# A change to a kernel

A Trainium2 kernel in raw Bass. Each change is traced through the code before it is run; then its result is given, and at the end why.

## The inputs

The reference program's inputs, by name, type and shape:

~~~text
x: float32 [1, 512, 512]
ctx_1024: float32 [1, 8192, 512]
L0_xattn_Wq: float32 [512, 512]
L0_xattn_bq: float32 [512]
L0_xattn_Wk: float32 [512, 512]
L0_xattn_bk: float32 [512]
L0_xattn_Wv: float32 [512, 512]
L0_xattn_bv: float32 [512]
L0_xattn_Wo: float32 [512, 512]
L0_xattn_bo: float32 [512]
L0_attn_w_qkv: float32 [512, 1536]
L0_attn_proj_matrix: float32 [16, 32, 128]
L0_attn_w_out: float32 [512, 512]
L0_attn_b_out: float32 [512]
L0_ffn_W1: float32 [2048, 512]
L0_ffn_b1: float32 [2048]
L0_ffn_W2: float32 [512, 2048]
L0_ffn_b2: float32 [512]
~~~

## The kernel

This version passes the check below. Parts that the changes do not touch are left out, as marked.

~~~python
from contextlib import ExitStack
import concourse.bass as bass
from concourse import mybir
F32 = mybir.dt.float32
F16 = mybir.dt.float16
BF16 = mybir.dt.bfloat16
ALU = mybir.AluOpType
ACT = mybir.ActivationFunctionType
AXX = mybir.AxisListType.X
RMAX = bass.bass_isa.ReduceOp.max
P = 128
E = 512
S = 512
KEYS = 8192
H = 16
D = E // H
HG = P // D
G = H // HG
KC = E // P
QT = S // P
CH = 1024
NCH = KEYS // CH
KB = CH // P
HALF = CH // 512
STEPS = NCH * G
PAIR = 2 * G
ROWS = 3 * D
SHIFT_UNIT = 64.0
SCALE = float(D) ** -0.5
FEAT = 128
FF = 2048
FT = FF // P
MAGIC = 1.5 * 2.0 ** 23
EPS = 1e-5
MX = [("MX", j, qt, kk) for j in range(HG) for qt in range(QT) for kk in range(HALF)]
PLAN = [
    MX[0:3] + [("KP", 0)] + MX[3:5],
    MX[5:8] + [("KP", 1)] + MX[8:10],
    MX[10:14],
    MX[14:17] + [("VP", 0)] + MX[17:19],
    MX[19:23],
    MX[23:27],
    MX[27:32],
    [("MB",), ("VP", 1)],
]
MX_END = 6
POOL_BLOCKS = 5
DVE_BLOCKS = 2
RING_P = 4
PER_STEP = sum(len(x) for x in PLAN)
FIRST = ([("KP0", m, h) for m in range(2) for h in range(HALF)]
         + [("XT", kc) for kc in range(KC)]
         + [("QP", g) for g in range(G)]
         + [("VP0", b) for b in range(KB)]
         + MX + [("MB",)])
BASE = len(FIRST)
def step_items(n):
    keep = {"KP": n + 2 < STEPS, "VP": n // G + 1 < NCH, "MX": n + 1 < STEPS, "MB": n + 1 < STEPS}
    return [[x for x in row if keep[x[0]]] for row in PLAN]
def first_item(n):
    return BASE + sum(len(r) for m in range(n) for r in step_items(m))
def cross_attention(nc, sb, ps, sem, ctx, t):
    Wk = sb("Wk", [P, KC, E], F32)
    Wv = sb("Wv", [P, KC, E], F32)
    bq = sb("bq", [P, G], F32)
    bk = sb("bk", [P, G], F32)
    ctxT = [sb(f"ctxT{i}", [P, KC, CH], F32) for i in range(2)]
    V = [sb(f"V{i}", [P, KB, E], F32) for i in range(2)]
# ... lines 69 to 72 left out
    kf = sb("kf", [P, CH], F32)
    KH = sb("KH", [P, CH], F16)
    KL = sb("KL", [P, CH], F16)
    probs = sb("probs", [P, RING_P, HG, S], F32)
    psum = sb("probs_sum", [P, HG, S], F32)
    ones = sb("ones", [P, D], F32)
# ... lines 79 to 90 left out
    ident, acc, den = t["ident"], t["acc"], t["den"]
    xn = probs[:, 0, :, :]
    xnT = probs[:, 1, :, :]
    qf = probs[:, 2, 0, :]
    QH = probs[:, 2, 1, :].bitcast(F16)[:, 0:S]
    QL = probs[:, 2, 1, :].bitcast(F16)[:, S:2 * S]
    scores = [ps(f"scores{i}", [P, 2, S], F32) for i in range(2)]
    numer = ps("numer", [P, S], F32)
    denom = ps("denom", [P, S], F32)
    ring = [ps(f"ring{i}", [P, 512], F32) for i in range(2)]
    loaded = {k: sem(f"loaded_{k}") for k in ("x", "wk", "wq", "wv", "b")}
    ctx_loaded = [sem(f"ctx_loaded{i}") for i in range(2)]
    pool_setup = sem("pool_setup")
    ring_full = [sem(f"ring_full{i}") for i in range(2)]
    ring_free = [sem(f"ring_free{i}") for i in range(2)]
    norm = sem("norm")
    std_ready = sem("std_ready")
    xn_ready = sem("xn_ready")
    q_split = sem("q_split")
    q_packed = sem("q_packed")
    k_split = sem("k_split")
    k_packed = [sem(f"k_packed{g}") for g in range(G)]
# ... lines 113 to 117 left out
    mrep_ready = sem("mrep_ready")
    drop_ready = sem("drop_ready")
    alpha_ready = sem("alpha_ready")
    row_loaded = [sem(f"row_loaded{i}") for i in range(2)]
    scaled = sem("scaled")
    merged = sem("merged")
    den_merged = sem("den_merged")
    pool_added = sem("pool_added")
    dve_added = sem("dve_added")
    def slot(k):
        return k % 2
    def use(k, i, more=0):
        return k // 2 + more + (PER_STEP * PAIR // 2) * i
    def items_of(engine_does, s, n, i):
        k = first_item(s)
        for b, row in enumerate(step_items(s if n is None else n)):
            for it in row:
                if it[0] in engine_does:
                    yield b, it, k
                k += 1
    def item_index(s, *item):
        if s is None:
            return FIRST.index(item)
        return first_item(s) + [it for row in step_items(s) for it in row].index(item)
    def loop(eng, body):
        turns = (NCH - 2) // 2
        with eng.Fori(0, turns) as i:
            for s in range(PAIR):
                body(s, i)
        for s in range(PAIR * turns, STEPS):
            body(s, 0)
    block = ctx.enter_context(nc.Block())
    @block.sync
    def _(sp):
        ctx_view = t["ctxT"].rearrange("(k p) n -> p k n", p=P)
        def pack_k(g):
            for j in range(HG):
                rows = slice(D * j, D * (j + 1))
                sp.dma_start(Kpack[g][0:D, j, :], KH[rows, :]).then_inc(k_packed[g], 16)
                sp.dma_start(Kpack[g][D:2 * D, j, :], KL[rows, :]).then_inc(k_packed[g], 16)
                sp.dma_start(Kpack[g][2 * D:3 * D, j, :], KH[rows, :]).then_inc(k_packed[g], 16)
        def shift_row(m_g, m_p, m_par):
            sp.dma_start(Qpack[ROWS:ROWS + 1, m_g * HG:(m_g + 1) * HG, :],
                         mq[m_p][0:P:D, m_g, :]).then_inc(row_loaded[m_par], 16)
        sp.dma_start(ctxT[0][:, :, :], ctx_view[:, :, 0:CH]).then_inc(ctx_loaded[0], 16)
        sp.dma_start(ctxT[1][:, :, :], ctx_view[:, :, CH:2 * CH]).then_inc(ctx_loaded[1], 16)
        for m in range(2):
            sp.wait_ge(k_split, m + 1)
            pack_k(m)
        for g in range(G):
            sp.wait_ge(q_split, g + 1)
            for j in range(HG):
                h, rows = g * HG + j, slice(D * j, D * (j + 1))
                sp.dma_start(Qpack[0:D, h, :], QH[rows, :]).then_inc(q_packed, 16)
                sp.dma_start(Qpack[D:2 * D, h, :], QH[rows, :]).then_inc(q_packed, 16)
                sp.dma_start(Qpack[2 * D:3 * D, h, :], QL[rows, :]).then_inc(q_packed, 16)
        k = item_index(None, "MB")
        sp.wait_ge(ring_free[slot(k)], use(k, 0, 2))
        shift_row(0, 0, 0)
        def step(s, i):
            g, c = s % G, s // G
            if s + 2 < STEPS:
                sp.wait_ge(k_split, s + 3 + PAIR * i)
                pack_k((s + 2) % G)
            if g == 2 and c + 2 < NCH:
                dst = ctxT[c % 2]
                cols = bass.ds(CH * (c + 2) + 2 * CH * i, CH)
                sp.dma_start(dst[:, :, :], ctx_view[:, :, cols]).then_inc(ctx_loaded[c % 2], 16)
            if s + 1 < STEPS:
                m = s + 1
                k = item_index(s, "MB")
                sp.wait_ge(ring_free[slot(k)], use(k, i, 2))
                shift_row(m % G, (m // G) % 2, m % 2)
        loop(sp, step)
    @block.gpsimd
    def _(pool):
        for name, w in (("wk", Wk), ("wq", Wq), ("wv", Wv)):
            pool.dma_start(w[:, :, :], t[name].rearrange("(k p) n -> p k n", p=P)).then_inc(loaded[name], 16)
        pool.memset(ident[:, :], 0.0).then_inc(pool_setup, 1)
        pool.wait_ge(pool_setup, 1)
        pool.affine_select(out=ident[:, :], in_=ident[:, :], compare_op=ALU.not_equal, fill=1.0,
                           base=0, pattern=[[-1, P]], channel_multiplier=1).then_inc(pool_setup, 1)
        def split_k(items, i):
            for k in items:
                pool.wait_ge(ring_free[slot(k)], use(k, i, 2))
            pool.tensor_tensor(KL[:, :], kf[:, :], KH[:, :], ALU.subtract).then_inc(k_split, 1)
        pool.sem_inc(pool_added, POOL_BLOCKS - 1)
        split_k([item_index(None, "KP0", 0, half) for half in range(HALF)], 0)
        split_k([item_index(None, "KP0", 1, half) for half in range(HALF)], 0)
        def step(s, i):
            g, c = s % G, s // G
            pool.wait_ge(alpha_ready, s + 1 + PAIR * i)
            pool.wait_ge(merged, s + 1 + PAIR * i)
            pool.tensor_tensor(acc[:, g, :], acc[:, g, :], alpha[s % 2][:, :], ALU.mult).then_inc(scaled, 1)
            pool.wait_ge(den_merged, s + 1 + PAIR * i)
            pool.tensor_tensor(den[:, g, :], den[:, g, :], alpha[s % 2][:, :], ALU.mult).then_inc(scaled, 1)
            for b in range(1, POOL_BLOCKS):
                for half in range(2):
                    pool.wait_ge(probs_ready[half], KB * s + b + 2 + KB * PAIR * i)
                first = probs[:, 0, :, :] if b == 1 else psum[:, :, :]
                if b > 1:
                    pool.wait_ge(pool_added, (POOL_BLOCKS - 1) * (s + 1) + b - 1 + (POOL_BLOCKS - 1) * PAIR * i)
                pool.tensor_tensor(psum[:, :, :], first, probs[:, b % RING_P, :, :], ALU.add).then_inc(pool_added, 1)
                if b == 2 and s + 2 < STEPS:
                    split_k([item_index(s, "KP", half) for half in range(HALF)], i)
        loop(pool, step)
    @block.scalar
    def _(act):
        act.dma_start(x[:, :, :], t["x_in"].rearrange("(q p) n -> p q n", p=P)).then_inc(loaded["x"], 16)
        act.dma_start(bq[:, :], t["bq"]).then_inc(loaded["b"], 16)
        act.dma_start(bk[:, :], t["bk"]).then_inc(loaded["b"], 16)
        act.sem_inc(probs_ready[0], 1)
        act.sem_inc(probs_ready[1], 1)
        def free(instr, k):
            return instr.then_inc(ring_free[slot(k)], 1)
        def k_out(g, half, k, i):
            act.wait_ge(ring_full[slot(k)], use(k, i, 1))
            cols = slice(512 * half, 512 * (half + 1))
            act.activation(kf[:, cols], ring[slot(k)][:, :], ACT.Identity, bias=bk[:, g:g + 1])
            free(act.activation(KH[:, cols], ring[slot(k)][:, :], ACT.Identity, bias=bk[:, g:g + 1]), k)
        act.wait_ge(loaded["b"], 32)
        k = 0
        for it in FIRST:
            if it[0] == "KP0":
                _, m, half = it
                if m > 0:
                    act.wait_ge(k_packed[m - 1], 16 * 3 * HG)
                k_out(m, half, k, 0)
                if (m, half) == (1, HALF - 1):
                    act.wait_ge(norm, 2)
                    act.activation(std[:, :], mv[:, :, 1], ACT.Sqrt, bias=eps[:, 0:1]).then_inc(std_ready, 1)
            elif it[0] == "QP":
                g = it[1]
                if g > 0:
                    act.wait_ge(q_split, g)
                act.wait_ge(ring_full[slot(k)], use(k, 0, 1))
                free(act.activation(qf, ring[slot(k)][:, :], ACT.Identity, bias=bq[:, g:g + 1]), k)
            elif it[0] == "VP0":
                act.wait_ge(ring_full[slot(k)], use(k, 0, 1))
                free(act.activation(V[0][:, it[1], :], ring[slot(k)][:, :], ACT.Copy), k)
            k += 1
        act.wait_ge(drop_ready, 1)
        act.activation(alpha[0][:, :], drop[0][:, :], ACT.Exp, scale=SHIFT_UNIT * SCALE).then_inc(alpha_ready, 1)
        def step(s, i):
            g, c = s % G, s // G
            work = {}
            k = first_item(s)
            for b, row in enumerate(step_items(s)):
                for it in row:
                    if it[0] in ("KP", "VP"):
                        work.setdefault(b, []).append((it, k))
                    k += 1
            for b in range(KB):
                for half in range(2):
                    act.wait_ge(scores_ready[half], KB * s + b + 1 + KB * PAIR * i)
                    if half == 0:
                        act.wait_ge(probs_used, KB * s + b + 1 + KB * PAIR * i)
                        before = (b - RING_P) % KB
                        if before < POOL_BLOCKS:
                            of_this = max(before, 1) if b >= RING_P else 0
                            act.wait_ge(pool_added, (POOL_BLOCKS - 1) * (s + 1 + PAIR * i) + of_this)
                        elif before < POOL_BLOCKS + DVE_BLOCKS:
                            act.wait_ge(dve_added, DVE_BLOCKS * s + before - POOL_BLOCKS + 1 + DVE_BLOCKS * PAIR * i)
                    act.activation(probs[:, b % RING_P, 2 * half:2 * half + 2, :], scores[half][:, :, :], ACT.Exp,
                                   scale=SCALE).then_inc(probs_ready[half], 1)
                for it, k in work.get(b, ()):
                    if it[0] == "KP":
                        if it[1] == 0:
                            m = s + 1
                            act.wait_ge(k_packed[m % G], 16 * 3 * HG * (m // G + 1) + 2 * 16 * 3 * HG * i)
                        k_out((s + 2) % G, it[1], k, i)
                    else:
                        act.wait_ge(ring_full[slot(k)], use(k, i, 1))
                        free(act.activation(V[(c + 1) % 2][:, 2 * g + it[1], :], ring[slot(k)][:, :], ACT.Copy), k)
            if s + 1 < STEPS:
                act.wait_ge(drop_ready, s + 2 + PAIR * i)
                act.wait_ge(scaled, 2 * (s + 1) + 2 * PAIR * i)
                act.activation(alpha[(s + 1) % 2][:, :], drop[(s + 1) % 2][:, :], ACT.Exp,
                               scale=SHIFT_UNIT * SCALE).then_inc(alpha_ready, 1)
        loop(act, step)
    @block.vector
    def _(dve):
        dve.memset(ones[:, :], 1.0)
        for g in range(G):
            dve.memset(Kpack[g][ROWS:ROWS + 1, :, :], SHIFT_UNIT)
        dve.memset(eps[:, :], EPS).then_inc(norm, 1)
        dve.memset(acc[:, :, :], 0.0)
        dve.memset(den[:, :, :], 0.0)
        dve.memset(rmax[:, :, :], -3.0e38)
        dve.memset(mq[1][:, :, :], 60000.0).then_inc(merged, 1)
        dve.sem_inc(den_merged, 1)
        dve.sem_inc(dve_added, DVE_BLOCKS)
        dve.wait_ge(loaded["x"], 16)
        for q in range(QT):
            dve.bn_stats(stats[:, q, :], x[:, q, :]).then_inc(max_chain, 1)
        dve.wait_ge(max_chain, QT)
        for q in range(QT):
# ... lines 315 to 323 left out
        chain = [QT + 1]
        def free(instr, k):
            return instr.then_inc(ring_free[slot(k)], 1)
        def max_part(it, k, i):
            _, j, qt, kk = it
            dve.wait_ge(ring_full[slot(k)], use(k, i, 1))
            free(dve.reduce_max(maxp[:, j * QT + qt, kk:kk + 1], ring[slot(k)][:, :], axis=AXX), k)
        def running_max(g, k_last, i, turn):
            dve.wait_ge(ring_free[slot(k_last)], use(k_last, i, 2))
            dve.wait_ge(ring_free[slot(k_last - 1)], use(k_last - 1, i, 2))
            dve.reduce_max(cmax[:, :], maxp[:, :, :], axis=AXX).then_inc(max_parts, 1)
            dve.wait_ge(max_parts, 2 * turn + 1 + 2 * PAIR * i)
            dve.tensor_tensor(rmax[:, g, :], rmax[:, g, :], cmax[:, :], ALU.max).then_inc(max_parts, 1)
            dve.wait_ge(max_parts, 2 * turn + 2 + 2 * PAIR * i)
            spread = rmax[:, g, :].rearrange("p (j q) -> p q j", j=HG).unsqueeze(3).broadcast_to([P, QT, HG, D])
            dve.tensor_copy(mrep[:, :, :, :], spread).then_inc(mrep_ready, 1)
        def shift(m_g, m_p, m_par, k, i, turn):
            dve.wait_ge(ring_full[slot(k)], use(k, i, 1))
            free(dve.tensor_scalar(mq[m_p][:, m_g, :], ring[slot(k)][:, :], -1.0 / SHIFT_UNIT, None, ALU.mult), k)
            dve.wait_ge(ring_free[slot(k)], use(k, i, 2))
            if turn is not None:
                dve.wait_ge(alpha_ready, turn + PAIR * i)
            dve.tensor_tensor(drop[m_par][:, :], mq[m_p][:, m_g, :], mq[1 - m_p][:, m_g, :],
                              ALU.subtract).then_inc(drop_ready, 1)
        for k, it in enumerate(FIRST):
            if it[0] == "XT":
                dve.wait_ge(ring_full[slot(k)], use(k, 0, 1))
                free(dve.tensor_copy(xnT[:, it[1], :], ring[slot(k)][:, :]), k)
            elif it[0] == "QP":
                dve.wait_ge(ring_free[slot(k)], use(k, 0, 2))
                if it[1] > 0:
                    dve.wait_ge(q_packed, 16 * 3 * HG * it[1])
# ... lines 356 to 359 left out
            elif it[0] == "MX":
                max_part(it, k, 0)
                k_last = k
            elif it[0] == "MB":
                running_max(0, k_last, 0, 0)
                dve.wait_ge(q_packed, 16 * 3 * H)
                shift(0, 0, 0, k, 0, None)
        def step(s, i):
            g, c = s % G, s // G
            m = s + 1
            k = first_item(s)
            k_last = None
            for b, row in enumerate(step_items(s)):
                for it in row:
                    if it[0] == "MX":
                        max_part(it, k, i)
                        k_last = k
                    elif it[0] == "MB":
                        shift(m % G, (m // G) % 2, m % 2, k, i, s + 1)
                    k += 1
                if b == MX_END and k_last is not None:
                    running_max(m % G, k_last, i, m)
                if b == KB - 1:
                    for d in range(DVE_BLOCKS):
                        bb = POOL_BLOCKS + d
                        if d == 0:
                            dve.wait_ge(pool_added, (POOL_BLOCKS - 1) * (s + 2 + PAIR * i))
                        else:
                            dve.wait_ge(dve_added, DVE_BLOCKS * (s + 1 + PAIR * i) + d)
                        for half in range(2):
                            dve.wait_ge(probs_ready[half], KB * s + bb + 2 + KB * PAIR * i)
                        dve.tensor_tensor(psum[:, :, :], psum[:, :, :], probs[:, bb % RING_P, :, :],
                                          ALU.add).then_inc(dve_added, 1)
            dve.wait_ge(probs_used, KB * (s + 1) + RING_P + KB * PAIR * i)
            dve.wait_ge(scaled, 2 * (s + 1) + 2 * PAIR * i)
            dve.tensor_tensor(acc[:, g, :], acc[:, g, :], numer[:, :], ALU.add).then_inc(merged, 1)
            dve.tensor_tensor(den[:, g, :], den[:, g, :], denom[:, :], ALU.add).then_inc(den_merged, 1)
        loop(dve, step)
    @block.tensor
    def _(pe):
        pe.sem_inc(ring_free[0], 1)
        pe.sem_inc(ring_free[1], 1)
        pe.sem_inc(probs_used, RING_P)
        def claim(k, i):
            pe.wait_ge(ring_free[slot(k)], use(k, i, 1))
            return ring[slot(k)]
        def full(instr, k):
            instr.then_inc(ring_full[slot(k)], 1)
        def k_product(g, src, half, k, i):
            out = claim(k, i)
            for kc in range(KC):
                ins = pe.matmul(out[:, :], Wk[:, kc, g * P:(g + 1) * P], src[:, kc, 512 * half:512 * (half + 1)],
                                start=kc == 0, stop=kc == KC - 1)
            full(ins, k)
        def v_product(src, kb, k, i):
            out = claim(k, i)
            for kc in range(KC):
                ins = pe.matmul(out[:, :], src[:, kc, kb * P:(kb + 1) * P], Wv[:, kc, :],
                                start=kc == 0, stop=kc == KC - 1)
            full(ins, k)
        def max_product(g, it, k, i):
            _, j, qt, kk = it
            out = claim(k, i)
            full(pe.matmul(out[:, :], Qpack[0:ROWS, g * HG + j, qt * P:(qt + 1) * P],
                           Kpack[g][0:ROWS, j, 512 * kk:512 * (kk + 1)], start=True, stop=True), k)
        def max_rows(k, i, turn):
            pe.wait_ge(mrep_ready, turn + PAIR * i)
            out = claim(k, i)
            for qt in range(QT):
                ins = pe.matmul(out[:, qt * P:(qt + 1) * P], mrep[:, qt, :, :].rearrange("p j r -> p (j r)"),
                                ident[:, :], start=True, stop=True)
            full(ins, k)
        pe.wait_ge(loaded["wk"], 16)
        pe.wait_ge(ctx_loaded[0], 16)
        for k, it in enumerate(FIRST):
            if it[0] == "KP0":
# ... lines 436 to 444 left out
            elif it[0] == "QP":
                if it[1] == 0:
                    pe.wait_ge(loaded["wq"], 16)
                    pe.wait_ge(ring_free[slot(k - 1)], use(k - 1, 0, 2))
                    pe.wait_ge(ring_free[slot(k - 2)], use(k - 2, 0, 2))
                out = claim(k, 0)
                for kc in range(KC):
# ... lines 452 to 458 left out
            elif it[0] == "MX":
                if it[1:] == (0, 0, 0):
                    pe.wait_ge(q_packed, 16 * 3 * H)
                    pe.wait_ge(k_packed[0], 16 * 3 * HG)
                max_product(0, it, k, 0)
            else:
                max_rows(k, 0, 1)
        def spread_sum(tile, start, stop):
            for j in range(HG):
                ins = pe.matmul(denom[D * j:D * (j + 1), :], ones[:, :], tile[:, j, :], start=start, stop=stop)
            return ins
        def weigh(s, b, i):
            c, g = s // G, s % G
            for half in range(2):
                pe.wait_ge(probs_ready[half], KB * s + b + 2 + KB * PAIR * i)
            if b == 0:
                pe.wait_ge(merged, s + 1 + PAIR * i)
            for j in range(HG):
                h = g * HG + j
                ins = pe.matmul(numer[D * j:D * (j + 1), :], V[c % 2][:, b, h * D:(h + 1) * D],
                                probs[:, b % RING_P, j, :], start=b == 0, stop=b == KB - 1)
            if b == KB - 1:
                pe.wait_ge(den_merged, s + 1 + PAIR * i)
                spread_sum(probs[:, b % RING_P, :, :], True, False)
                pe.wait_ge(dve_added, DVE_BLOCKS * (s + 2 + PAIR * i))
                ins = spread_sum(psum[:, :, :], False, True)
            ins.then_inc(probs_used, 1)
        def step(s, i):
            c, g = s // G, s % G
            m, m2 = s + 1, s + 2
            pe.wait_ge(row_loaded[s % 2], 16 * (s // 2 + 1) + 16 * (PAIR // 2) * i)
            def item(it, k):
                if it[0] == "KP":
                    m2c = m2 // G
                    if it[1] == 0:
                        pe.wait_ge(ctx_loaded[m2c % 2], 16 * (m2c // 2 + 1) + 16 * i)
                    k_product(m2 % G, ctxT[m2c % 2], it[1], k, i)
                elif it[0] == "VP":
                    if it[1] == 0:
                        pe.wait_ge(ctx_loaded[(c + 1) % 2], 16 * ((c + 1) // 2 + 1) + 16 * i)
                    v_product(ctxT[(c + 1) % 2], 2 * g + it[1], k, i)
                elif it[0] == "MX":
                    if it[1:] == (0, 0, 0):
                        pe.wait_ge(k_packed[m % G], 16 * 3 * HG * (m // G + 1) + 2 * 16 * 3 * HG * i)
                    max_product(m % G, it, k, i)
                else:
                    max_rows(k, i, s + 2)
            k = first_item(s)
            for b, row in enumerate(step_items(s)):
                todo = list(zip(row, range(k, k + len(row))))
                k += len(row)
                for half in range(2):
                    pe.wait_ge(probs_ready[half], KB * s + b + 1 + KB * PAIR * i)
                    for jj in range(2):
                        j = 2 * half + jj
                        ins = pe.matmul(scores[half][:, jj, :], Kpack[g][0:ROWS + 1, j, b * P:(b + 1) * P],
                                        Qpack[0:ROWS + 1, g * HG + j, :], start=True, stop=True)
                    ins.then_inc(scores_ready[half], 1)
                    if todo and todo[0][0][0] == "MX":
                        item(*todo.pop(0))
                if b > 0:
                    weigh(s, b - 1, i)
                while todo:
                    item(*todo.pop(0))
            weigh(s, KB - 1, i)
        loop(pe, step)
def tokens(nc, sb, ps, sem, ctx, t):
    x = sb("x", [P, QT, E], F32)
    ident, acc, den, eps = t["ident"], t["acc"], t["den"], t["eps"]
    Wo = sb("Wo", [P, G, E], F32)
    Wqkv = sb("Wqkv", [P, KC, 3 * E], F32)
    proj = sb("proj", [P, G, FEAT], F32)
    Wout = sb("Wout", [P, G, E], F32)
# ... lines 532 to 608 left out
    def _(sp):
        sp.dma_start(x[:, :, :], t["x_in"].rearrange("(q p) n -> p q n", p=P)).then_inc(w_loaded["x"], 16)
        sp.dma_start(bv[:, :], t["bv"]).then_inc(w_loaded["bv"], 16)
        sp.dma_start(Wo[:, :, :], t["wo"].rearrange("(k p) n -> p k n", p=P)).then_inc(w_loaded["wo"], 16)
        sp.dma_start(bo[:, :], t["bo"].partition_broadcast(P)).then_inc(w_loaded["bo"], 16)
        sp.dma_start(Wqkv[:, :, :], t["wqkv"].rearrange("(k p) n -> p k n", p=P)).then_inc(w_loaded["wqkv"], 16)
        sp.dma_start(proj[:, :, :], t["proj"].rearrange("(g j) d f -> (j d) g f", j=HG)).then_inc(w_loaded["proj"], 16)
        sp.dma_start(W1[:, :, :], t["w1T"].rearrange("(k p) n -> p k n", p=P)).then_inc(w_loaded["w1"], 16)
        sp.dma_start(W2[:, :, :], t["w2T"].rearrange("(k p) n -> p k n", p=P)).then_inc(w_loaded["w2"], 16)
        sp.dma_start(Wout[:, :, :], t["wout"].rearrange("(k p) n -> p k n", p=P)).then_inc(w_loaded["wout"], 16)
        sp.dma_start(bout[:, :], t["bout"].partition_broadcast(P)).then_inc(w_loaded["bout"], 16)
        sp.dma_start(b1[:, :], t["b1"]).then_inc(w_loaded["b1"], 16)
        sp.dma_start(b2[:, :], t["b2"].partition_broadcast(P)).then_inc(w_loaded["b2"], 16)
        out_view = t["out"].rearrange("(q p) n -> p q n", p=P)
        for q in range(QT):
            sp.wait_ge(out_ready, q + 1)
            sp.dma_start(out_view[:, q, :], xn[:, q, :]).then_inc(stored, 16)
        sp.wait_ge(stored, 16 * QT)
    @block.gpsimd
    def _(pool):
        pool.wait_ge(w_loaded["x"], 16)
        pool.wait_ge(w_loaded["bo"], 16)
        for q in range(QT):
            ins = pool.tensor_tensor(x[:, q, :], x[:, q, :], bo[:, :], ALU.add)
        ins.then_inc(xb_ready, 1)
        pool.tensor_copy(identb[:, :], ident[:, :])
        pool.memset(vones[:, :, :, D:D + 1], 1.0).then_inc(w_step, 1)
        pool.wait_ge(w_abs, 2)
        pool.partition_all_reduce(wmax[:, 2:4], wmax[:, 0:2], P, RMAX).then_inc(w_all, 1)
        pool.wait_ge(w_scale, 1)
        n = 1
        for w, wq, inv, rows in ((W1, W1q, small[:, 2:3], KC), (W2, W2q, small[:, 3:4], FT)):
            width = 8192 // rows
            for r in range(0, rows, rows // 4):
                v = w[:, r:r + rows // 4, :]
                pool.tensor_scalar(v, v, inv, MAGIC, ALU.mult, ALU.add).then_inc(w_step, 1)
                pool.wait_ge(w_step, n + 1)
                pool.tensor_scalar(v, v, MAGIC - 127.0, MAGIC + 127.0, ALU.max, ALU.min).then_inc(w_step, 1)
                pool.wait_ge(w_step, n + 2)
                n += 2
                pool.tensor_scalar(wq[:, r:r + rows // 4, :], v, -MAGIC, None, ALU.add).then_inc(w_quant, 1)
        pool.wait_ge(w_loaded["bout"], 16)
        pool.wait_ge(x_new, 1)
        for q in range(QT):
            ins = pool.tensor_tensor(x[:, q, :], x[:, q, :], bout[:, :], ALU.add)
        ins.then_inc(xb_ready, 1)
        pool.wait_ge(y_range, 1)
        pool.partition_all_reduce(small[:, 6:8], small[:, 4:6], P, RMAX).then_inc(y_all, 1)
        pool.wait_ge(w_loaded["b2"], 16)
        pool.wait_ge(x_new, 2)
        for q in range(QT):
            ins = pool.tensor_tensor(x[:, q, :], x[:, q, :], b2[:, :], ALU.add)
        ins.then_inc(xb_ready, 1)
        pool.wait_ge(h_range, 1)
        pool.partition_all_reduce(small[:, 16:18], small[:, 14:16], P, RMAX).then_inc(h_all, 1)
    @block.scalar
    def _(act):
        act.wait_ge(stat_ready, 1)
        act.activation(std[:, :], mv[:, :, 1], ACT.Sqrt, bias=eps[:, 0:1]).then_inc(std_ready, 1)
        for k in range(3 * G):
            act.wait_ge(qkv_full, k + 1)
            src = bank[k % 4]
            if k < G:
                dst = qT[:, k, :]
            elif k < 2 * G:
                dst = kT[:, k - G, :]
            else:
                dst = vones[:, k - 2 * G, :, 0:D]
                src = src[:, :].rearrange("p (h d) -> p h d", d=D)
            act.activation(dst, src if k >= 2 * G else src[:, :], ACT.Copy).then_inc(qkv_out, 1)
        for hd in range(H):
            act.wait_ge(q_scores, hd + 1)
            if hd > 0:
                act.wait_ge(q_feats, hd)
            act.activation(feat[0], bank[0][:, :], ACT.Exp).then_inc(q_acts, 1)
            act.activation(feat[1], bank[0][:, :], ACT.Relu).then_inc(q_acts, 1)
            act.wait_ge(k_scores, hd + 1)
            if hd > 0:
                act.wait_ge(k_feats, hd)
            act.activation(feat[2], bank[1][:, :], ACT.Exp).then_inc(k_acts, 1)
            act.activation(feat[3], bank[1][:, :], ACT.Relu).then_inc(k_acts, 1)
        act.wait_ge(stat_ready, 2)
        act.activation(std[:, :], mv[:, :, 1], ACT.Sqrt, bias=eps[:, 0:1]).then_inc(std_ready, 1)
        act.wait_ge(w_loaded["b1"], 16)
        act.wait_ge(w_scale, 2)
        for f in range(FT):
            act.wait_ge(h_full, f + 1)
            act.activation(h[:, f // 4, (f % 4) * S:(f % 4 + 1) * S], bank[f % 4][:, :], ACT.Gelu,
                           bias=b1[:, f:f + 1], scale=small[:, 13:14]).then_inc(h_ready, 1)
    @block.vector
    def _(dve):
        chain = [0]
        def link(ins):
            chain[0] += 1
            ins.then_inc(own, 1)
            dve.wait_ge(own, chain[0])
# ... lines 705 to 717 left out
        def residual(turn):
            dve.wait_ge(xb_ready, turn)
            for q in range(QT):
                dve.wait_ge(proj_out, QT * (turn - 1) + q + 1)
                ins = dve.tensor_tensor(x[:, q, :], bank[4 + q][:, :], x[:, q, :], ALU.add)
            ins.then_inc(x_new, 1)
            dve.wait_ge(x_new, turn)
        def affine_scale(at, lohi, inv, scale, lo, hi):
            v = small
            link(dve.tensor_tensor(v[:, scale], v[:, at], v[:, lohi], ALU.add))
            link(dve.tensor_scalar(v[:, scale], v[:, scale], 1.0 / 255.0, 1e-8, ALU.mult, ALU.max))
            link(dve.reciprocal(v[:, inv], v[:, scale]))
            link(dve.tensor_tensor(v[:, lo], v[:, lohi], v[:, inv], ALU.mult))
            link(dve.tensor_scalar(v[:, lo], v[:, lo], MAGIC, MAGIC, ALU.add, ALU.subtract))
            link(dve.tensor_scalar(v[:, lo], v[:, lo], -128.0, None, ALU.add))
            link(dve.tensor_scalar(v[:, lo], v[:, lo], -128.0, 127.0, ALU.max, ALU.min))
            link(dve.tensor_scalar(v[:, hi], v[:, lo], -1.0, MAGIC + 127.0, ALU.mult, ALU.add))
            link(dve.tensor_scalar(v[:, lo], v[:, lo], -1.0, MAGIC - 128.0, ALU.mult, ALU.add))
# ... lines 736 to 743 left out
        for g in range(G):
            dve.tensor_scalar(zT[:, g, :], acc[:, g, :], bv[:, g:g + 1], None, ALU.add).then_inc(z_ready, 1)
        residual(1)
        norm(1, xn).then_inc(xn_ready, 1)
        for kc in range(KC):
            dve.wait_ge(turned, kc + 1)
            dve.tensor_copy(xnT[:, kc, :], bank[kc][:, :]).then_inc(xnT_ready, 1)
        for n, (k, w) in enumerate((("w1", W1), ("w2", W2))):
            dve.wait_ge(w_loaded[k], 16)
            dve.tensor_reduce(wmax[:, n:n + 1], w[:, :, :].rearrange("p a b -> p (a b)"), axis=AXX, op=ALU.max,
                              apply_absolute_value=True).then_inc(w_abs, 1)
        dve.wait_ge(w_all, 1)
        link(dve.tensor_scalar(small[:, 0:2], wmax[:, 2:4], 1.0 / 127.0, 1e-8, ALU.mult, ALU.max))
        dve.reciprocal(small[:, 2:4], small[:, 0:2]).then_inc(w_scale, 1)
        def elu(hd, dst, a, acts, out_sem):
            dve.wait_ge(acts, 2 * hd + 2)
            dve.scalar_tensor_tensor(dst, feat[a], 1.0, feat[a + 1], ALU.min, ALU.add).then_inc(out_sem, 1)
        for g in range(G):
            for j in range(HG):
# ... lines 763 to 781 left out
        link(dve.tensor_reduce(small[:, 8:9], y, axis=AXX, op=ALU.min))
        dve.tensor_scalar(small[:, 5:6], small[:, 8:9], -1.0, None, ALU.mult).then_inc(y_range, 1)
        dve.wait_ge(y_all, 1)
        affine_scale(col(6), col(7), col(9), col(10), col(11), col(12))
        dve.tensor_tensor(small[:, 13:14], small[:, 10:11], small[:, 0:1], ALU.mult).then_inc(w_scale, 1)
        link(dve.tensor_scalar(y, y, small[:, 9:10], MAGIC, ALU.mult, ALU.add))
        link(dve.tensor_scalar(y, y, small[:, 11:12], small[:, 12:13], ALU.max, ALU.min))
        dve.tensor_scalar(yq[:, :, :].rearrange("p a b -> p (a b)"), y, -MAGIC, None, ALU.add).then_inc(y_quant, 1)
        dve.wait_ge(w_quant, 8)
        for kc in range(KC):
            dve.wait_ge(y_turned, kc + 1)
            dve.tensor_copy(yT[:, kc, :], bank[kc][:, :].bitcast(BF16)[:, 0:S]).then_inc(yT_ready, 1)
        for f in range(FT):
            dve.wait_ge(h_ready, f + 1)
# ... lines 796 to 800 left out
        link(dve.tensor_reduce(small[:, 18:19], hmm[:, 1, :], axis=AXX, op=ALU.min))
        dve.tensor_scalar(small[:, 15:16], small[:, 18:19], -1.0, None, ALU.mult).then_inc(h_range, 1)
        dve.wait_ge(h_all, 1)
        affine_scale(col(16), col(17), col(19), col(20), col(21), col(22))
        link(dve.tensor_tensor(small[:, 23:24], small[:, 20:21], small[:, 1:2], ALU.mult))
        for r in range(4):
# ... lines 807 to 809 left out
            dve.tensor_scalar(hq[:, 4 * r:4 * r + 4, :].rearrange("p a b -> p (a b)"), v, -MAGIC, None,
                              ALU.add).then_inc(h_quant, 1)
        dve.wait_ge(xb_ready, 3)
        for q in range(QT):
            dve.wait_ge(out_full, q + 1)
            dve.scalar_tensor_tensor(xn[:, q, :], bank[4 + q][:, :], small[:, 23:24], x[:, q, :],
                                     ALU.mult, ALU.add).then_inc(out_ready, 1)
    @block.tensor
    def _(pe):
        def project(lhs, w, ready, turn):
            for q in range(QT):
                for g in range(G):
                    if q == 0:
                        pe.wait_ge(ready, g + 1)
                    ins = pe.matmul(bank[4 + q][:, :], lhs[:, g, q * P:(q + 1) * P], w[:, g, :],
                                    start=g == 0, stop=g == G - 1)
                ins.then_inc(proj_out, 1)
# ... lines 827 to 829 left out
        for kc in range(KC):
# ... lines 831 to 833 left out
        pe.wait_ge(w_loaded["wqkv"], 16)
        pe.wait_ge(xnT_ready, KC)
        for k in range(3 * G):
            if k >= 4:
# ... lines 838 to 848 left out
        def features(hd):
            g, rows = hd // HG, slice(D * (hd % HG), D * (hd % HG + 1))
            if hd > 0:
                pe.wait_ge(q_acts, 2 * hd)
            pe.matmul(bank[0][:, :], proj[rows, g, :], qT[rows, g, :], start=True, stop=True).then_inc(q_scores, 1)
            if hd > 0:
                pe.wait_ge(k_acts, 2 * hd)
# ... lines 856 to 859 left out
        def state(hd):
            pe.wait_ge(k_feats, hd + 1)
            if hd >= 2:
                pe.wait_ge(kv_out, hd - 1)
            for q in range(QT):
                ins = pe.matmul(bank[2 + hd % 2][:, 0:D + 1], kfeat[hd % 2][:, q, :], vones[:, q, hd, :],
                                start=q == 0, stop=q == QT - 1)
            ins.then_inc(kv_full, 1)
# ... lines 868 to 887 left out
        for kc in range(KC):
# ... lines 889 to 891 left out
            ins.then_inc(y_turned, 1)
        pe.wait_ge(yT_ready, KC)
        pe.wait_ge(w_quant, 8)
        for f in range(FT):
# ... lines 896 to 908 left out
def program(nc, t, stop_after=None):
    with ExitStack() as outer:
        def makers(ctx):
            def sb(name, shape, dt):
                return ctx.enter_context(nc.sbuf_tensor(name, shape, dt))
            def ps(name, shape):
                return ctx.enter_context(nc.psum_tensor(name, shape, F32))
            def sem(name):
                return ctx.enter_context(nc.semaphore(name))
            return sb, (lambda name, shape, dt=F32: ps(name, shape)), sem
        sb, _, sem = makers(outer)
        t["ident"] = sb("ident", [P, P], F32)
        t["acc"] = sb("acc", [P, G, S], F32)
        t["den"] = sb("den", [P, G, S], F32)
# ... lines 923 to 929 left out
def kernel(**inputs):
# ... lines 931 to 934 left out
    def columns(v):
        return np.ascontiguousarray(v.reshape(-1, P).T)
# ... lines 937 to 948 left out
    for name, v in host.items():
        arrays[f"in_{name}"] = np.ascontiguousarray(v)
        t[name] = nc.dram_tensor(f"in_{name}", v.shape, mybir.dt.from_np(v.dtype), kind="ExternalInput").ap()
    t["out"] = nc.dram_tensor("out", (S, E), F32, kind="ExternalOutput").ap()
# ... lines 953 to 956 left out
~~~

## The check

Each version is built for the chip and then run in the instruction-level simulator with its race detector on. The run must end, and the outputs must be finite and agree with the reference within bounds. A version can fail by a data race, a semaphore race, a deadlock, NaN or inf, wrong values, a read of memory that it has not written, or a refusal by the build. The simulator fills memory that was never written with NaN and refuses most reads of bytes that still belong to an earlier tile.

## Change 1, to the kernel above

~~~diff
--- before.py
+++ after.py
@@ -33,16 +33,8 @@
 MAGIC = 1.5 * 2.0 ** 23
 EPS = 1e-5
 MX = [("MX", j, qt, kk) for j in range(HG) for qt in range(QT) for kk in range(HALF)]
-PLAN = [
-    MX[0:3] + [("KP", 0)] + MX[3:5],
-    MX[5:8] + [("KP", 1)] + MX[8:10],
-    MX[10:14],
-    MX[14:17] + [("VP", 0)] + MX[17:19],
-    MX[19:23],
-    MX[23:27],
-    MX[27:32],
-    [("MB",), ("VP", 1)],
-]
+PLAN = [MX[0:5], MX[5:10], MX[10:15], MX[15:20], MX[20:24], MX[24:28], MX[28:32], [("MB",)]]
+SIDE = [("DN", 0), ("KP", 0), ("KP", 1), ("VP", 0), ("VP", 1)]
 MX_END = 6
 POOL_BLOCKS = 5
 DVE_BLOCKS = 2
@@ -55,8 +47,10 @@
          + MX + [("MB",)])
 BASE = len(FIRST)
 def step_items(n):
-    keep = {"KP": n + 2 < STEPS, "VP": n // G + 1 < NCH, "MX": n + 1 < STEPS, "MB": n + 1 < STEPS}
-    return [[x for x in row if keep[x[0]]] for row in PLAN]
+    return PLAN if n + 1 < STEPS else [[] for row in PLAN]
+def side_items(n):
+    keep = {"DN": True, "KP": n + 2 < STEPS, "VP": n // G + 1 < NCH}
+    return [x for x in SIDE if keep[x[0]]]
 def first_item(n):
     return BASE + sum(len(r) for m in range(n) for r in step_items(m))
 def cross_attention(nc, sb, ps, sem, ctx, t):
@@ -96,13 +90,15 @@
     QL = probs[:, 2, 1, :].bitcast(F16)[:, S:2 * S]
     scores = [ps(f"scores{i}", [P, 2, S], F32) for i in range(2)]
     numer = ps("numer", [P, S], F32)
-    denom = ps("denom", [P, S], F32)
+    side = ps("side", [P, S], F32)
     ring = [ps(f"ring{i}", [P, 512], F32) for i in range(2)]
     loaded = {k: sem(f"loaded_{k}") for k in ("x", "wk", "wq", "wv", "b")}
     ctx_loaded = [sem(f"ctx_loaded{i}") for i in range(2)]
     pool_setup = sem("pool_setup")
     ring_full = [sem(f"ring_full{i}") for i in range(2)]
     ring_free = [sem(f"ring_free{i}") for i in range(2)]
+    side_full = sem("side_full")
+    side_free = sem("side_free")
     norm = sem("norm")
     std_ready = sem("std_ready")
     xn_ready = sem("xn_ready")
@@ -121,24 +117,20 @@
     row_loaded = [sem(f"row_loaded{i}") for i in range(2)]
     scaled = sem("scaled")
     merged = sem("merged")
-    den_merged = sem("den_merged")
     pool_added = sem("pool_added")
     dve_added = sem("dve_added")
     def slot(k):
         return k % 2
     def use(k, i, more=0):
         return k // 2 + more + (PER_STEP * PAIR // 2) * i
-    def items_of(engine_does, s, n, i):
-        k = first_item(s)
-        for b, row in enumerate(step_items(s if n is None else n)):
-            for it in row:
-                if it[0] in engine_does:
-                    yield b, it, k
-                k += 1
+    def side_use(s, item, i, more=0):
+        return (sum(len(side_items(n)) for n in range(s)) + side_items(s).index(item) + more
+                + len(SIDE) * PAIR * i)
     def item_index(s, *item):
         if s is None:
             return FIRST.index(item)
         return first_item(s) + [it for row in step_items(s) for it in row].index(item)
+    last_side = sum(len(side_items(n)) for n in range(STEPS)) + 1
     def loop(eng, body):
         turns = (NCH - 2) // 2
         with eng.Fori(0, turns) as i:
@@ -197,29 +189,36 @@
         pool.wait_ge(pool_setup, 1)
         pool.affine_select(out=ident[:, :], in_=ident[:, :], compare_op=ALU.not_equal, fill=1.0,
                            base=0, pattern=[[-1, P]], channel_multiplier=1).then_inc(pool_setup, 1)
-        def split_k(items, i):
-            for k in items:
-                pool.wait_ge(ring_free[slot(k)], use(k, i, 2))
+        def split_k():
             pool.tensor_tensor(KL[:, :], kf[:, :], KH[:, :], ALU.subtract).then_inc(k_split, 1)
         pool.sem_inc(pool_added, POOL_BLOCKS - 1)
-        split_k([item_index(None, "KP0", 0, half) for half in range(HALF)], 0)
-        split_k([item_index(None, "KP0", 1, half) for half in range(HALF)], 0)
+        for half in range(HALF):
+            k = item_index(None, "KP0", 0, half)
+            pool.wait_ge(ring_free[slot(k)], use(k, 0, 2))
+        split_k()
+        for half in range(HALF):
+            k = item_index(None, "KP0", 1, half)
+            pool.wait_ge(ring_free[slot(k)], use(k, 0, 2))
+        split_k()
         def step(s, i):
             g, c = s % G, s // G
             pool.wait_ge(alpha_ready, s + 1 + PAIR * i)
             pool.wait_ge(merged, s + 1 + PAIR * i)
             pool.tensor_tensor(acc[:, g, :], acc[:, g, :], alpha[s % 2][:, :], ALU.mult).then_inc(scaled, 1)
-            pool.wait_ge(den_merged, s + 1 + PAIR * i)
+            pool.wait_ge(side_free, side_use(s, ("DN", 0), i, 2))
             pool.tensor_tensor(den[:, g, :], den[:, g, :], alpha[s % 2][:, :], ALU.mult).then_inc(scaled, 1)
             for b in range(1, POOL_BLOCKS):
+                if b == 1:
+                    pool.wait_ge(side_full, side_use(s, ("DN", 0), i, 1))
                 for half in range(2):
                     pool.wait_ge(probs_ready[half], KB * s + b + 2 + KB * PAIR * i)
                 first = probs[:, 0, :, :] if b == 1 else psum[:, :, :]
                 if b > 1:
                     pool.wait_ge(pool_added, (POOL_BLOCKS - 1) * (s + 1) + b - 1 + (POOL_BLOCKS - 1) * PAIR * i)
                 pool.tensor_tensor(psum[:, :, :], first, probs[:, b % RING_P, :, :], ALU.add).then_inc(pool_added, 1)
-                if b == 2 and s + 2 < STEPS:
-                    split_k([item_index(s, "KP", half) for half in range(HALF)], i)
+                if b == 3 and s + 2 < STEPS:
+                    pool.wait_ge(side_free, side_use(s, ("KP", HALF - 1), i, 2))
+                    split_k()
         loop(pool, step)
     @block.scalar
     def _(act):
@@ -230,11 +229,10 @@
         act.sem_inc(probs_ready[1], 1)
         def free(instr, k):
             return instr.then_inc(ring_free[slot(k)], 1)
-        def k_out(g, half, k, i):
-            act.wait_ge(ring_full[slot(k)], use(k, i, 1))
+        def k_out(g, half, src):
             cols = slice(512 * half, 512 * (half + 1))
-            act.activation(kf[:, cols], ring[slot(k)][:, :], ACT.Identity, bias=bk[:, g:g + 1])
-            free(act.activation(KH[:, cols], ring[slot(k)][:, :], ACT.Identity, bias=bk[:, g:g + 1]), k)
+            act.activation(kf[:, cols], src[:, :], ACT.Identity, bias=bk[:, g:g + 1])
+            return act.activation(KH[:, cols], src[:, :], ACT.Identity, bias=bk[:, g:g + 1])
         act.wait_ge(loaded["b"], 32)
         k = 0
         for it in FIRST:
@@ -242,7 +240,8 @@
                 _, m, half = it
                 if m > 0:
                     act.wait_ge(k_packed[m - 1], 16 * 3 * HG)
-                k_out(m, half, k, 0)
+                act.wait_ge(ring_full[slot(k)], use(k, 0, 1))
+                free(k_out(m, half, ring[slot(k)]), k)
                 if (m, half) == (1, HALF - 1):
                     act.wait_ge(norm, 2)
                     act.activation(std[:, :], mv[:, :, 1], ACT.Sqrt, bias=eps[:, 0:1]).then_inc(std_ready, 1)
@@ -260,13 +259,6 @@
         act.activation(alpha[0][:, :], drop[0][:, :], ACT.Exp, scale=SHIFT_UNIT * SCALE).then_inc(alpha_ready, 1)
         def step(s, i):
             g, c = s % G, s // G
-            work = {}
-            k = first_item(s)
-            for b, row in enumerate(step_items(s)):
-                for it in row:
-                    if it[0] in ("KP", "VP"):
-                        work.setdefault(b, []).append((it, k))
-                    k += 1
             for b in range(KB):
                 for half in range(2):
                     act.wait_ge(scores_ready[half], KB * s + b + 1 + KB * PAIR * i)
@@ -276,19 +268,22 @@
                         if before < POOL_BLOCKS:
                             of_this = max(before, 1) if b >= RING_P else 0
                             act.wait_ge(pool_added, (POOL_BLOCKS - 1) * (s + 1 + PAIR * i) + of_this)
-                        elif before < POOL_BLOCKS + DVE_BLOCKS:
+                        elif before == KB - 1:
+                            act.wait_ge(side_full, side_use(s, ("DN", 0), i, 1))
+                        else:
                             act.wait_ge(dve_added, DVE_BLOCKS * s + before - POOL_BLOCKS + 1 + DVE_BLOCKS * PAIR * i)
                     act.activation(probs[:, b % RING_P, 2 * half:2 * half + 2, :], scores[half][:, :, :], ACT.Exp,
                                    scale=SCALE).then_inc(probs_ready[half], 1)
-                for it, k in work.get(b, ()):
+                it = SIDE[(b + 1) // 2] if b % 2 else None
+                if it in side_items(s):
+                    act.wait_ge(side_full, side_use(s, it, i, 1))
                     if it[0] == "KP":
                         if it[1] == 0:
                             m = s + 1
                             act.wait_ge(k_packed[m % G], 16 * 3 * HG * (m // G + 1) + 2 * 16 * 3 * HG * i)
-                        k_out((s + 2) % G, it[1], k, i)
+                        k_out((s + 2) % G, it[1], side).then_inc(side_free, 1)
                     else:
-                        act.wait_ge(ring_full[slot(k)], use(k, i, 1))
-                        free(act.activation(V[(c + 1) % 2][:, 2 * g + it[1], :], ring[slot(k)][:, :], ACT.Copy), k)
+                        act.activation(V[(c + 1) % 2][:, 2 * g + it[1], :], side[:, :], ACT.Copy).then_inc(side_free, 1)
             if s + 1 < STEPS:
                 act.wait_ge(drop_ready, s + 2 + PAIR * i)
                 act.wait_ge(scaled, 2 * (s + 1) + 2 * PAIR * i)
@@ -303,9 +298,10 @@
         dve.memset(eps[:, :], EPS).then_inc(norm, 1)
         dve.memset(acc[:, :, :], 0.0)
         dve.memset(den[:, :, :], 0.0)
+        dve.memset(psum[:, :, :], 0.0)
+        dve.memset(probs[:, RING_P - 1, :, :], 0.0)
         dve.memset(rmax[:, :, :], -3.0e38)
         dve.memset(mq[1][:, :, :], 60000.0).then_inc(merged, 1)
-        dve.sem_inc(den_merged, 1)
         dve.sem_inc(dve_added, DVE_BLOCKS)
         dve.wait_ge(loaded["x"], 16)
         for q in range(QT):
@@ -364,6 +360,10 @@
                 running_max(0, k_last, 0, 0)
                 dve.wait_ge(q_packed, 16 * 3 * H)
                 shift(0, 0, 0, k, 0, None)
+        def denominators(s, i):
+            dve.wait_ge(side_full, side_use(s, ("DN", 0), i, 1) if s < STEPS else last_side)
+            gb = (s - 1) % G
+            dve.tensor_tensor(den[:, gb, :], den[:, gb, :], side[:, :], ALU.add).then_inc(side_free, 1)
         def step(s, i):
             g, c = s % G, s // G
             m = s + 1
@@ -377,6 +377,8 @@
                     elif it[0] == "MB":
                         shift(m % G, (m // G) % 2, m % 2, k, i, s + 1)
                     k += 1
+                if b == 0:
+                    denominators(s, i)
                 if b == MX_END and k_last is not None:
                     running_max(m % G, k_last, i, m)
                 if b == KB - 1:
@@ -393,12 +395,13 @@
             dve.wait_ge(probs_used, KB * (s + 1) + RING_P + KB * PAIR * i)
             dve.wait_ge(scaled, 2 * (s + 1) + 2 * PAIR * i)
             dve.tensor_tensor(acc[:, g, :], acc[:, g, :], numer[:, :], ALU.add).then_inc(merged, 1)
-            dve.tensor_tensor(den[:, g, :], den[:, g, :], denom[:, :], ALU.add).then_inc(den_merged, 1)
         loop(dve, step)
+        denominators(STEPS, 0)
     @block.tensor
     def _(pe):
         pe.sem_inc(ring_free[0], 1)
         pe.sem_inc(ring_free[1], 1)
+        pe.sem_inc(side_free, 1)
         pe.sem_inc(probs_used, RING_P)
         def claim(k, i):
             pe.wait_ge(ring_free[slot(k)], use(k, i, 1))
@@ -463,10 +466,13 @@
                 max_product(0, it, k, 0)
             else:
                 max_rows(k, 0, 1)
-        def spread_sum(tile, start, stop):
-            for j in range(HG):
-                ins = pe.matmul(denom[D * j:D * (j + 1), :], ones[:, :], tile[:, j, :], start=start, stop=stop)
-            return ins
+        def denominators(s, i):
+            pe.wait_ge(side_free, side_use(s, ("DN", 0), i, 1) if s < STEPS else last_side)
+            pe.wait_ge(dve_added, DVE_BLOCKS * (s + 1 + PAIR * i))
+            for tile, start in ((probs[:, (KB - 1) % RING_P, :, :], True), (psum, False)):
+                for j in range(HG):
+                    ins = pe.matmul(side[D * j:D * (j + 1), :], ones[:, :], tile[:, j, :], start=start, stop=not start)
+            ins.then_inc(side_full, 1)
         def weigh(s, b, i):
             c, g = s // G, s % G
             for half in range(2):
@@ -477,32 +483,35 @@
                 h = g * HG + j
                 ins = pe.matmul(numer[D * j:D * (j + 1), :], V[c % 2][:, b, h * D:(h + 1) * D],
                                 probs[:, b % RING_P, j, :], start=b == 0, stop=b == KB - 1)
-            if b == KB - 1:
-                pe.wait_ge(den_merged, s + 1 + PAIR * i)
-                spread_sum(probs[:, b % RING_P, :, :], True, False)
-                pe.wait_ge(dve_added, DVE_BLOCKS * (s + 2 + PAIR * i))
-                ins = spread_sum(psum[:, :, :], False, True)
             ins.then_inc(probs_used, 1)
         def step(s, i):
             c, g = s // G, s % G
             m, m2 = s + 1, s + 2
             pe.wait_ge(row_loaded[s % 2], 16 * (s // 2 + 1) + 16 * (PAIR // 2) * i)
             def item(it, k):
-                if it[0] == "KP":
-                    m2c = m2 // G
-                    if it[1] == 0:
-                        pe.wait_ge(ctx_loaded[m2c % 2], 16 * (m2c // 2 + 1) + 16 * i)
-                    k_product(m2 % G, ctxT[m2c % 2], it[1], k, i)
-                elif it[0] == "VP":
-                    if it[1] == 0:
-                        pe.wait_ge(ctx_loaded[(c + 1) % 2], 16 * ((c + 1) // 2 + 1) + 16 * i)
-                    v_product(ctxT[(c + 1) % 2], 2 * g + it[1], k, i)
-                elif it[0] == "MX":
+                if it[0] == "MX":
                     if it[1:] == (0, 0, 0):
                         pe.wait_ge(k_packed[m % G], 16 * 3 * HG * (m // G + 1) + 2 * 16 * 3 * HG * i)
                     max_product(m % G, it, k, i)
                 else:
                     max_rows(k, i, s + 2)
+            def side_product(it, kc):
+                if kc == 0:
+                    pe.wait_ge(side_free, side_use(s, it, i, 1))
+                if it[0] == "KP":
+                    cc, kg, half = m2 // G, m2 % G, it[1]
+                    if kc == 0 and half == 0:
+                        pe.wait_ge(ctx_loaded[cc % 2], 16 * (cc // 2 + 1) + 16 * i)
+                    ins = pe.matmul(side[:, :], Wk[:, kc, kg * P:(kg + 1) * P],
+                                    ctxT[cc % 2][:, kc, 512 * half:512 * (half + 1)], start=kc == 0, stop=kc == KC - 1)
+                else:
+                    cc, kb = c + 1, 2 * g + it[1]
+                    if kc == 0 and it[1] == 0:
+                        pe.wait_ge(ctx_loaded[cc % 2], 16 * (cc // 2 + 1) + 16 * i)
+                    ins = pe.matmul(side[:, :], ctxT[cc % 2][:, kc, kb * P:(kb + 1) * P], Wv[:, kc, :],
+                                    start=kc == 0, stop=kc == KC - 1)
+                if kc == KC - 1:
+                    ins.then_inc(side_full, 1)
             k = first_item(s)
             for b, row in enumerate(step_items(s)):
                 todo = list(zip(row, range(k, k + len(row))))
@@ -516,12 +525,21 @@
                     ins.then_inc(scores_ready[half], 1)
                     if todo and todo[0][0][0] == "MX":
                         item(*todo.pop(0))
-                if b > 0:
+                if b == 0:
+                    denominators(s, i)
+                else:
                     weigh(s, b - 1, i)
-                while todo:
+                if todo:
                     item(*todo.pop(0))
+                it = SIDE[b // 2 + 1]
+                for kc in range(KC // 2):
+                    if it in side_items(s):
+                        side_product(it, KC // 2 * (b % 2) + kc)
+                    if todo:
+                        item(*todo.pop(0))
             weigh(s, KB - 1, i)
         loop(pe, step)
+        denominators(STEPS, 0)
 def tokens(nc, sb, ps, sem, ctx, t):
     x = sb("x", [P, QT, E], F32)
     ident, acc, den, eps = t["ident"], t["acc"], t["den"], t["eps"]
~~~

### Trace

1. Hunks in order.
   - `PLAN` loses KP and VP; `SIDE` lists DN, KP0, KP1, VP0, VP1; `step_items` and `side_items` filter them.
   - PSUM `denom` becomes `side`, same shape; semaphores `side_full` and `side_free` appear; `den_merged` goes; `side_use` and `last_side` count uses of `side`.
   - Pool: `split_k` loses its ring waits; `den` scaling waits on `side_free`; block 1 waits on `side_full`; the split moves to b == 3.
   - ACT: `k_out` takes a source; the wait for block 7's slot gains `side_full`; odd b drains a side item.
   - DVE: memsets of `psum` and `probs` slot 3; `denominators` after row 0 and after the loop.
   - PE: `side_free` seed of 1, `denominators`, `side_product`, and a new order inside each row.

2. Constants. D=32, HG=4, G=4, KC=4, KB=8, NCH=8, STEPS=32, PAIR=8, and the loop runs 3 turns of 8 steps, then steps 24..31. The new `PLAN` rows hold 5,5,5,5,4,4,4,1, so PER_STEP=33. `PER_STEP * PAIR // 2` = 132 exactly, and 264 items per turn is even, so slot parity repeats over turns. BASE is 4+4+4+8+32+1 = 53. `side_items` is full for n < 28, drops VP from 28 and KP from 30. Every looped step (at most 23 in real terms) is full, so `len(SIDE) * PAIR * i` = 40·i matches. The ring and side counts agree with the issue counts.

3. First reads of the zeroed tiles. At s=0 PE reads `probs` slot 3 (7 % 4) and `psum`; does anyone write them first? `dve.memset(psum...)` and `dve.memset(probs[:, RING_P - 1...])` do. `dve.sem_inc(dve_added, DVE_BLOCKS)` is a sequencer act and proves no completion: the Trainium skill's PSUM page says such an increment can fire while the engine's work is in flight. However, step 0 begins with `pe.wait_ge(row_loaded[0], 16)`. That DMA follows `ring_free` for the first MB, raised by DVE's `shift` multiply, which sits far behind the memsets on a strict FIFO queue with completion waits between. The read is covered.

4. Reuse of slot 3 and `psum`. ACT at b=3 has before = (3−4)%8 = 7 and waits `side_full` for DN(s), so slot 3 is rewritten only after the denominator read. Pool's b == 1 write into `psum` has the same wait. PE's `dve_added >= 2*(s+1)` equals the seed 2 plus two per finished step, so the sum of step s−1 is complete. These buffers are ordered in both directions.

5. Does the PE's row order agree with its consumers' order? Take step 0, row b=0, `todo` = MX0..MX4. In the score loop, half 0 is followed by `item(*todo.pop(0))` (MX0) and half 1 by MX1. Then `denominators(s, i)` runs: `side_use(0, ("DN", 0), 0, 1)` = 0+0+1 = 1, met by the seed `pe.sem_inc(side_free, 1)`; `dve_added >= 2` is met; the last matmul raises `side_full` to 1. `if todo:` pops MX2. Next `it = SIDE[0 // 2 + 1]` = KP0, in `side_items(0)`, and the `kc` loop calls `side_product(KP0, 0)` before popping MX3.

6. The wait in that call. `kc == 0` gives `pe.wait_ge(side_free, side_use(0, ("KP", 0), 0, 1))` = 1+1 = 2. `side_free` stands at 1. Its incrementers are the seed, DVE's `denominators`, and ACT's two drains. ACT's first drain is at b=1 and waits `side_full >= 2`, which KP0's own last matmul raises. Only DVE's `denominators(0)` can supply the second count.

7. Where DVE does that. In DVE's `step`, `for it in row:` calls `max_part(it, k, i)` for all of MX0..MX4, and `k += 1` closes that inner body. `if b == 0: denominators(s, i)` is indented at the level of `if b == MX_END`, so it follows the whole row. Could DVE reach it with only MX0..MX2 issued? `max_part` starts with `dve.wait_ge(ring_full[slot(k)], use(k, i, 1))`. First items: k = 53 (MX0), 54, 55 (MX2), 56 (MX3). For k=56, slot 0, `use` = 28+1 = 29. Slot 0 fills come from even k 0..54, which is 28. The 29th is MX3 itself, not issued.

8. Closing the circle. PE holds at `side_free >= 2` ahead of MX3 in its instruction stream. DVE holds at `ring_full[0] >= 29` ahead of its denominator add. Each needs the other. The Trainium skill allows PE only to pull weight loads ahead while matmuls stay in program order, so MX3 cannot pass the stalled KP0 matmul. No schedule avoids it.

9. Is the stall reached? MX0 needs slot 1's previous use (k=51) freed by `max_part`, and MX1 needs k=52 freed by the first `shift`; both happen in the FIRST pass. MX2 (k=55, slot 1) needs MX0 freed, which DVE does. `row_loaded` and the scores' `probs_ready >= 1` are seeded or delivered by earlier work. Nothing printed stops earlier.

10. Remaining places, briefly. `side` replaces `denom` one for one, so PSUM use does not grow. Pool touches only SBUF, and the new memsets are ordinary SBUF writes. Pool's `split_k` at b == 3 waits for KP1's drain, after KP0's on ACT's in-order queue, so `kf` and `KH` would be complete. ACT's drains at b=1,3,5,7 match PE's completing `kc` = 3 in the same rows. The unprinted lines (statistics, the query pass, tokens) hold none of the names in the circle.

11. Weighing. The buffers and counts line up, but the order inside row 0 does not: PE asks for the freed `side` bank between MX2 and MX3, while DVE frees it only after MX4. The block is certain on every schedule and falls in step 0, ahead of any numeric result. The forecast is a deadlock.

Verdict before the run: it deadlocks (chance of passing: 3 in 100).

### Result

The version deadlocked.

~~~text
DeadlockException: Deadlock detected!
simulate(): machine quiescent with 8 timeline(s) still parked — deadlock:
  Core 0: ACT waits for PE, PE waits for ACT.
  The program has branches, so an instruction said to be still to come may never run.
  Core 0: ACT is stuck at I-1050 (EventSemaphore, just before kernel.py:275): scores_ready0 (Sem124) is 1 and must be >= 2. PE I-4464 (Matmult, kernel.py:523) adds 1 on each pass of its loop, and PE is stuck in that loop at I-9342; 127 more instructions would add to it.
  Core 0: PE is stuck at I-9342 (FusedRegOps, just before kernel.py:505): side_free (Sem113) is 1 and must be >= 2. ACT I-1070 (Activation, kernel.py:235) would add 1, but comes 7 instructions after I-1050, where ACT is stuck; 68 more instructions would add to it.
  Core 0: SP is stuck at I-144 (DMACopy, kernel.py:148): k_split (Sem119) is 2 and must be >= 3. PL I-467 (TensorTensor, kernel.py:193) would add 1, but comes 14 instructions after I-435, where PL is stuck; 13 more instructions would add to it.
  Core 0: PL is stuck at I-435 (TensorTensor, kernel.py:209): side_free (Sem113) is 1 and must be >= 2. ACT I-1070 (Activation, kernel.py:235) would add 1, but comes 7 instructions after I-1050, where ACT is stuck; 68 more instructions would add to it.
  Core 0: DVE is stuck at I-2485 (TensorReduce, kernel.py:326): ring_full0 (Sem108) is 28 and must be >= 29. PE I-4482 (Matmult, kernel.py:426) adds 1 on each pass of its loo
~~~

## Trying a fix

Steps 6 to 8 found this circle: DVE's line, ring_full0 at 28 needing 29, is the wait for MX3, and PE's, side_free at 1 needing 2, is KP0's first wait. The cut falls inside DVE's line. DVE must add the denominators before row 0's maxima.

~~~diff
--- before.py
+++ after.py
@@ -370,4 +370,5 @@
             k = first_item(s)
             k_last = None
+            denominators(s, i)
             for b, row in enumerate(step_items(s)):
                 for it in row:
@@ -378,6 +379,4 @@
                         shift(m % G, (m // G) % 2, m % 2, k, i, s + 1)
                     k += 1
-                if b == 0:
-                    denominators(s, i)
                 if b == MX_END and k_last is not None:
                     running_max(m % G, k_last, i, m)
~~~

Before DN, PE issues only MX0 and MX1, whose ring slots the previous pass freed, so DN reaches `side_full` with no help from this step's maxima. DVE then raises `side_free` to 2, and KP0 and Pool proceed. No count changes, and the empty rows of step 31 still get their add. The risk is a second fault behind this one, in the order of ACT's drains or in a race; the traced waits show none. Chance of passing: 85 in 100.

The patched version passed the check.

The run confirms that DVE's add placed ahead of row 0 breaks the circle; the patched version was not run on a chip. The patch cures the fault and keeps the whole change, but the maxima of MX0 and MX1 now wait for DN. "DVE must add the denominators before row 0's maxima" is too strong: after MX1 would do, with a call for the empty rows. "PE issues only MX0 and MX1" omits row 0's score products.

## Why change 1 failed

The rule comes from the code's semaphore counts: a bank's release must not stand behind an item that its next claim holds back. Before the change, KP0 used the ring, where its claim needed just MX1 freed, and `denom` was claimed in block 7's `weigh` against the preceding step's `den_merged`. A chip would hang too: an unsatisfiable set of waits is what the Trainium skill's hang page lists first, though no chip run shows it (not run).

The trace in hindsight. The forecast was right, and by the real cause; steps 5 to 8 decided it, and the result confirms step 9, since both stalls are reached. One sentence was false, without effect on the forecast: step 10 says that the unprinted lines hold none of the names in the circle. Those lines cannot be read, and PE's left-out FIRST lines must fill the ring for XT and QP, since the 28 fills of step 7 count them. The patched version keeps the memsets and slot-3 waits of steps 3 and 4 and the side counts of step 2, and its pass under the race detector agrees with them in the simulator.

To carry over. When a buffer bank is shared by items woven between those of another ring, list each engine's order of waits, item by item, and check that the bank's consumer can release it for the producer's next claim on it without needing a ring item queued behind that claim.
